# Gated graph mixing, two routed expert layers and an LSTM between

A Trainium2 kernel in raw Bass, and a series of changes to it. Each change is traced through the code, then its result is given.

The kernel is written in raw engine streams that only semaphores order: SP loads and stores, PE multiplies, ACT and DVE work on tiles, and Pool finishes most first-layer layer-norm statistics and issues the indirect DMAs. X holds 64 tiles of 128 tokens, treated as NA = 8 groups, NG = 16 four-tile blocks and two halves of NH = 32 tiles. The first layer normalises and mixes each group, then computes router logits block by block through bank 6, `part_sb` and bank 7. For each half, DVE turns the logits into destinations, Pool scatters rows into `sorted_in`, the expert stage writes `sorted_out`, and Pool gathers back into XN. A graph and LSTM stage follows, and then a second routed layer, in which Pool scatters rows of `XR` into `expert_in` and expert results into `expert_out`.

## The inputs

The reference program's inputs, by name, type and shape:

~~~text
x: float32 [32, 256, 128]
adj: float32 [256, 256]
L0_gnn_bias_in: float32 [256, 128]
L0_gnn_bias_out: float32 [256, 128]
L0_gnn_gate_w_in: float32 [128, 1]
L0_gnn_gate_b_in: float32 [256, 1]
L0_gnn_gate_w_out: float32 [128, 1]
L0_gnn_gate_b_out: float32 [256, 1]
L0_gnn_loop_gate: float32 [128, 1]
L0_ffn_W1: float32 [128, 512]
L0_ffn_b1: float32 [512]
L0_ffn_Wg: float32 [512, 8]
L0_ffn_bg: float32 [8]
L0_ffn_Wd: float32 [8, 512, 128]
L0_ffn_bd: float32 [8, 128]
L1_gnn_Wg0: float32 [128, 128]
L1_gnn_bg0: float32 [128]
L1_gnn_Wg1: float32 [128, 128]
L1_gnn_bg1: float32 [128]
L1_gnn_Wih: float32 [4, 512, 128]
L1_gnn_Whh: float32 [4, 512, 128]
L1_gnn_bih: float32 [4, 512]
L1_gnn_bhh: float32 [4, 512]
L1_ffn_router_w: float32 [8, 128]
L1_ffn_w1: float32 [8, 341, 128]
L1_ffn_w2: float32 [8, 128, 341]
L1_ffn_w3: float32 [8, 341, 128]
~~~

## The kernel

This version passes the check below. Parts that the changes do not touch are left out, as marked.

~~~python
from contextlib import ExitStack, contextmanager
import concourse.bass as bass
from concourse import mybir
P = 128
F32 = mybir.dt.float32
I32 = mybir.dt.int32
U32 = mybir.dt.uint32
ALU = mybir.AluOpType
ACT = mybir.ActivationFunctionType
AX_X = mybir.AxisListType.X
PE_ENGINE = mybir.EngineType.PE
DVE_ENGINE = mybir.EngineType.DVE
SP_ENGINE = mybir.EngineType.SP
LN_EPS = 1e-5
RSQRT_MAGIC = 0x5F3759DF
TOPK_EPS = 1e-9
BANK = 512
QUAD = 32
def bcast(ap, axis, n):
    v = ap.unsqueeze(axis)
    shape = list(v.shape)
    shape[axis] = n
    return v.broadcast_to(shape)
class HiddenSems:
    def __init__(self, tr, xt, h, act, lg):
        self.tr, self.xt, self.h, self.act, self.lg = tr, xt, h, act, lg
class RouteSems(HiddenSems):
    def __init__(self, xn, tr, xt, h, act, lg, st, flat, ranks, ranks_sb, mask, tiles):
        super().__init__(tr, xt, h, act, lg)
        self.xn, self.st = xn, st
        self.flat, self.ranks, self.ranks_sb, self.mask, self.tiles = flat, ranks, ranks_sb, mask, tiles
@contextmanager
def pairs(eng, first, end):
    with eng.Fori(0, (end - first) // 2) as h:
        yield 2 * h + first
def build(nc, x, adj_t, bias_io, gate_w, gate_b, w1, b1, wg, bg, wd, bd, g0_w, g0_b, g1_w, g1_b, wih_t, whh_t, bih, bhh,
          router_t, up_t, down_t, out):
    TOK, D = x.shape
    NTILE = TOK // P
    N = adj_t.shape[0]
    MC = N // P
    E = router_t.shape[1]
    HID = w1.shape[1]
    KH = HID // P
    UP = up_t.shape[2] // 2
    KU = -(-UP // P)
    HC = UP // KU
    MAX_SKIP = wih_t.shape[0]
    GATES = 4
    assert D == P and E == 8 and MC == 2 and MAX_SKIP == 4 and HC * KU == UP
    HALVES = 2
    NH = NTILE // HALVES
    NSLOT0 = -(-(NH + E - 1) // 4) * 4
    NSLOT1 = -(-(2 * NH + E - 1) // 8) * 8
    with ExitStack() as ctx:
        def sb(name, shape, dt=F32):
            return ctx.enter_context(nc.sbuf_tensor("sb_" + name, shape, dt))
        def sem(name):
            return ctx.enter_context(nc.semaphore(name))
        DR = D + 4
        sorted_in = [nc.dram_tensor(f"sorted_in{h}", [NSLOT0 * P, D], F32, kind="Internal").ap() for h in range(HALVES)]
        sorted_out = [nc.dram_tensor(f"sorted_out{h}", [NSLOT0 * P, D], F32, kind="Internal").ap() for h in range(HALVES)]
        expert_in = [nc.dram_tensor(f"expert_in{h}", [NSLOT1 * P, DR], F32, kind="Internal").ap() for h in range(HALVES)]
        PADS = HALVES * NSLOT1 * P
        expert_out = nc.dram_tensor("expert_out", [PADS + 2 * TOK, D], F32, kind="Internal").ap()
        X = sb("X", [P, NTILE, D])
# ... lines 67 to 69 left out
        XN = R1[:, :].rearrange("p (t d) -> p t d", d=D)
        XR = R1[:, 0:NH * DR].rearrange("p (t d) -> p t d", d=DR)
        xn = [sb(f"xn{u}", [P, 8, D]) for u in range(2)]
        XS = sb("XS", [P, 2 * 8 * DR])
# ... lines 74 to 92 left out
        BIG = sb("BIG", [P, 4 * 2 * UP + E * KU * D])
# ... lines 94 to 107 left out
        ST = sb("ST", [P, NTILE, 6])
        MEAN = sb("MEAN", [P, NTILE])
        RSTD = sb("RSTD", [P, NTILE])
# ... lines 111 to 114 left out
        LG = sb("LG", [P, NTILE, E])
        NMR = sb("NMR", [P, NTILE])
        GT = sb("GT", [P, NTILE])
# ... lines 118 to 122 left out
        bank = [ctx.enter_context(nc.psum_tensor(f"bank{i}", [P, BANK], F32)) for i in range(8)]
# ... lines 124 to 133 left out
        NX = 8
# ... lines 135 to 158 left out
        WA_ALL, WB_ALL, W_ALL = 16 * len(loads_a), 16 * len(loads_b), 16 * len(loads_w)
        NA = NTILE // 8
# ... lines 161 to 165 left out
        LN_BATCHES = ((0, 1), (1, 4), (4, 8))
        GATE_BATCHES = ((0, 1), (1, 4), (4, 6), (6, 8))
        def gate_bank(g):
            return 6 if batch_of(g, GATE_BATCHES) == 1 else 7
        def batch_of(g, batches):
            return [g < end for first, end in batches].index(True)
# ... lines 172 to 176 left out
        ZW = 8 * D
# ... lines 178 to 183 left out
        def link(eng, ins):
            ins.then_inc(dve_step, 1)
            n_dve[0] += 1
            eng.wait_ge(dve_step, n_dve[0])
        def route_sems(tag):
            return RouteSems(*(sem(f"{tag}_{n}") for n in (
                "normed", "transposed", "copied", "hidden", "gelu", "logits", "staged",
                "softmax", "ranks", "ranks_copied", "mask", "tiles")))
        rb, rd = route_sems("b1"), route_sems("d1")
        b1_part, b1_part_sb = sem("b1_partial"), sem("b1_partial_sb")
        NG = NTILE // 4
        Ht = [view(R2, u * KH * BANK, KH, BANK) for u in range(2)]
        EH = E * NH
        part_sb = [view(R2, 2 * KH * BANK + 8 * EH + u * BANK, BANK) for u in range(2)]
        class RouteSpace:
            def __init__(self, region, at):
                self.oh = [view(region, at + k * EH, E, NH) for k in range(2)]
                self.mask, self.tot, self.cum, self.rank, self.w1, self.w2 = (
                    view(region, at + k * EH, E, NH) for k in range(2, 8))
                self.tcmp = view(region, at, NSLOT1, E)
        space = {(0, 0): RouteSpace(R2, 2 * KH * BANK), (0, 1): RouteSpace(R2, 2 * KH * BANK),
                 (1, 0): RouteSpace(XS, 0), (1, 1): RouteSpace(R2, 2 * KH * BANK)}
        small = sb("small", [P, 6, E])
        wts = sb("wts", [P, 4, NH])
        dest_f = sb("dest_f", [P, 2, NH])
        te = sb("te", [P, HALVES, NSLOT1])
        def by_token(v):
            return v.rearrange("p e t -> p (e t)").rearrange("p (t e) -> p t e", e=E)
        def flat(v):
            return v.rearrange("p e t -> p (e t)")
        s_scat = {l: [sem(f"{'bd'[l]}_scattered{h}") for h in range(HALVES)] for l in range(2)}
        first_in = [sem(f"b_first_scattered{i}") for i in range(2)]
        s_gath = [sem(f"b_gathered{i}") for i in range(NX)]
        b2_in = [sem("b2_in0"), sem("b2_in1")]
        b2_tr, b2_xt, b2_h, b2_act, b2_y, b2_yo = (sem("b2_" + n) for n in "tr xt h act y yo".split())
        r2 = HiddenSems(b2_tr, b2_xt, b2_h, b2_act, b2_y)
        nsd, nsg = sem("d1_norm_step"), sem("g_norm_step")
        b2_out = [sem("b2_out0"), sem("b2_out1")]
        NB2 = HALVES * NSLOT0 // 4
        xs = [view(XS, u * 8 * D, 8, D) for u in range(2)]
        yb = [view(R3, u * BANK, 4, D) for u in range(2)]
# ... lines 225 to 227 left out
        F = R2
        WK = NH * P
# ... lines 230 to 246 left out
        RING = 8
# ... lines 248 to 255 left out
        NF = NH // 8
# ... lines 257 to 260 left out
        GH = NH // MC
# ... lines 262 to 264 left out
        for p, parts in ((1, 8), (2, 4), (3, 4), (4, 2)):
            nw = N // p
            edges = [nw * i // parts for i in range(parts + 1)]
            for i in range(0, parts, 2):
                for t in range(p):
                    for s in range(2):
                        lstm_steps.append((p, t, s, edges[i + s], edges[i + s + 1] - edges[i + s]))
        NL = len(lstm_steps)
        assert all(cw * GH <= BANK for p, t, s, w0, cw in lstm_steps)
        SCATTER_STEP = 8
        def nodes_of(p, t, w0, cw):
            first = w0 * p + t
            return Fn[:, first:first + (cw - 1) * p + 1:p, :]
        def gates_of(t):
            return (0, 2, 1, 3) if t > 0 else (0, 2, 3)
        gates_before, sums_before = [0], [0]
        for step in lstm_steps:
            gates_before.append(gates_before[-1] + len(gates_of(step[1])))
            sums_before.append(sums_before[-1] + (step[1] > 0))
# ... lines 284 to 311 left out
        def wait_from(eng, semaphore, value):
            if not (isinstance(value, int) and value == 0):
                eng.wait_ge(semaphore, value)
# ... lines 315 to 321 left out
        def known_below(g, n):
            return isinstance(g, int) and g < n
        NGH = NG // HALVES
        NXH = NX // HALVES
# ... lines 326 to 329 left out
        def _(sp):
            for g in range(NX):
                sp.dma_start(X[:, 8 * g:8 * g + 8, :],
                             x.rearrange("(t p) d -> p t d", p=P)[:, 8 * g:8 * g + 8, :]).then_inc(x_in[g], 16)
                if g == 0:
                    for dst, src in loads_a:
                        sp.dma_start(dst, src).then_inc(wa_in, 16)
            for dst, src in loads_b:
                sp.dma_start(dst, src).then_inc(wb_in, 16)
            for dst, src in loads_w:
                sp.dma_start(dst, src).then_inc(w_in, 16)
            sp.wait_ge(zero_ready, 1)
            sp.wait_ge(w_in, W_ALL)
            for rows in sorted_in + expert_in:
                zv = rows.rearrange("(p n) d -> p (n d)", p=P)
                n = zv.shape[1]
                for i in range(0, n, ZW):
                    sp.dma_start(zv[:, i:min(i + ZW, n)], zero[:, 0:min(ZW, n - i)]).then_inc(zeroed, 16)
            def rows_of(rows, g, n):
                return rows[bass.ds(g * (n * P), n * P), :].rearrange("(t p) d -> p t d", p=P)
            def b2_store(g, k, u):
                half = b2_half[1]
                sp.wait_ge(b2_yo, g + 1)
                sp.dma_start(rows_of(sorted_out[half], g - half * B2H, 4), yb[u]).then_inc(b2_out[u], 16)
            def b2_load(g, u):
                half = b2_half[0]
                if not known_below(g, 2):
                    sp.wait_ge(b2_tr, g - 1)
                sp.dma_start(xs[u][:, 0:4, :], rows_of(sorted_in[half], g - half * B2H, 4)).then_inc(b2_in[u], 16)
            b2_half = [0, 0]
            def b2_both(g, k, u):
                b2_load(g, u)
                b2_store(g - 2, k - 1, u)
            for i in range(2):
                sp.wait_ge(first_in[i], 8 * NH)
            sp.wait_ge(a_t1, NA)
            b2_load(0, 0)
            b2_load(1, 1)
            for half in range(HALVES):
                first = half * B2H
                if half > 0:
                    sp.wait_ge(s_scat[0][half], 16 * NH)
                    b2_half[0] = half
                    for g in range(first, first + 2):
                        b2_both(g, g // 2, g % 2)
# ... lines 375 to 384 left out
            def d2_load(g):
                half, u = g // D2H, g % 2
                if g >= 2:
                    sp.wait_ge(d2_tr, g - 1)
                    sp.wait_ge(d2_meta, g - 1)
                sp.dma_start(xe[u], rows_of(expert_in[half], g - half * D2H, 8)).then_inc(d2_in[u], 16)
            def d2_weights(g):
                tile_list = tile_e[:, :, :].rearrange("a h s -> a (h s)")
# ... lines 393 to 395 left out
                for j in range(8):
                    if g > 0:
                        sp.wait_ge(d2_h, 8 * g - 7 + j)
                    elif j == 4:
                        sp.wait_ge(l_g, HALVES * gates_before[NL])
                    sp.dma_start(wst[j], up_t[bass.ds(er[j], 1), :, :].rearrange("a p n -> p (a n)")).then_inc(d2_up_in[j], 16)
            def d3_load(half):
                sp.wait_ge(s_scat[1][HALVES - 1], 32 * NH)
                for i in range(RING):
                    sp.wait_ge(d2_out[i], 128 * len(range(i, (half + 1) * D2H, RING)))
# ... lines 406 to 411 left out
            def d3_store(half):
                for i in range(NF):
                    g = half * NF + i
                    sp.wait_ge(d3_x, 2 * g + 2)
                    sp.dma_start(out.rearrange("(t p) d -> p t d", p=P)[:, 8 * g:8 * g + 8, :],
                                 X[:, 8 * g:8 * g + 8, :]).then_inc(out_sem, 16)
            sp.wait_ge(rd.tiles, 1)
            d2_weights(0)
            sp.wait_ge(s_scat[1][0], 32 * NH)
            d2_load(0)
            d2_load(1)
            for g in range(1, ND2):
                if g + 1 < ND2:
                    if g + 1 == D2H:
                        sp.wait_ge(s_scat[1][1], 32 * NH)
                    d2_load(g + 1)
                d2_weights(g)
# ... lines 429 to 436 left out
        def _(pool):
            def step(ins):
                ins.then_inc(pool_step, 1)
                n_pool[0] += 1
                pool.wait_ge(pool_step, n_pool[0])
# ... lines 442 to 458 left out
            pool.iota(iota_s[:, :], [[1, NSLOT1]], base=0, channel_multiplier=0,
                      allow_small_or_imprecise_dtypes=True).then_inc(const_ready, 1)
            def ln_finish(lo, hi, negated, done):
                me, ve, mo, vo = (ST[:, lo:hi, i] for i in (1, 2, 4, 5))
                s, d, v, t = (ln_p[:, i, 0:hi - lo] for i in range(4))
                guess = ln_pi[:, 0:hi - lo]
                pool.tensor_tensor(s, me, mo, ALU.add)
                pool.tensor_tensor(d, me, mo, ALU.subtract)
                step(pool.tensor_tensor(v, ve, vo, ALU.add))
                pool.tensor_scalar(MEAN[:, lo:hi], s, 0.5, None, ALU.mult)
                pool.tensor_scalar(v, v, 1.0 / D, LN_EPS, ALU.mult, ALU.add)
                step(pool.tensor_scalar(d, d, 0.5, None, ALU.mult))
                step(pool.tensor_tensor(d, d, d, ALU.mult))
                step(pool.tensor_tensor(v, v, d, ALU.add))
                step(pool.tensor_scalar(guess, v.bitcast(I32), -0.5, float(RSQRT_MAGIC), ALU.mult, ALU.add))
                y = guess.bitcast(F32)
                for i in range(3):
                    step(pool.tensor_tensor(t, y, y, ALU.mult))
                    step(pool.tensor_tensor(t, t, v, ALU.mult))
                    step(pool.tensor_scalar(t, t, -0.5, 1.5, ALU.mult, ALU.add))
                    ins = pool.tensor_tensor(RSTD[:, lo:hi], y, t, ALU.mult)
                    if i < 2 or negated:
                        step(ins)
                    y = RSTD[:, lo:hi]
                if negated:
                    step(pool.tensor_tensor(t, MEAN[:, lo:hi], RSTD[:, lo:hi], ALU.mult))
                    ins = pool.tensor_scalar(NMR[:, lo:hi], t, -1.0, None, ALU.mult)
                ins.then_inc(done, 1)
            for first, end in LN_BATCHES:
                pool.wait_ge(a_st, end)
                ln_finish(8 * first, 8 * end, True, a_ln)
            for g in range(1, NA - 1):
                pool.wait_ge(a_st2, g + 1)
                ln_finish(8 * g, 8 * g + 8, False, a_rstd)
            def scatter(layer, half, r, K):
                pool.wait_ge(r.tiles, half + 1)
                if half == 0:
                    pool.wait_ge(zeroed, ZEROS)
                rows, src = (sorted_in, XN[:, half * NH:(half + 1) * NH, :]) if layer == 0 else (expert_in, XR)
                for t in range(half * NH, (half + 1) * NH):
                    if (layer, half) == (0, 0) and t >= 2:
                        pool.wait_ge(first_in[t % 2], 16 * (t // 2))
                    if (layer, half) == (0, 1):
                        pool.wait_ge(b2_h, KH * 2 + 7 * (t - NH) // 8)
                    elif (layer, half) == (1, 0):
                        pool.wait_ge(l_h, NL + SCATTER_STEP + (NL - 1 - SCATTER_STEP) * t // NH)
                    for k in range(K):
                        pool.indirect_dma_start(
                            out=rows[half], out_offset=bass.IndirectOffsetOnAxis(ap=dest_i[:, k, t:t + 1], axis=0),
                            in_=src[:, t - half * NH, :], in_offset=None).then_inc(
                                first_in[t % 2] if (layer, half) == (0, 0) else s_scat[layer][half], 16)
            def gather(half):
                done = (half + 1) * B2H
                pool.wait_ge(b2_out[0], 16 * (done - done // 2))
                pool.wait_ge(b2_out[1], 16 * (done // 2))
                if half == 0:
                    for i in range(2):
                        pool.wait_ge(first_in[i], 8 * NH)
                else:
                    pool.wait_ge(s_scat[0][half], 16 * NH)
                for t in range(half * NH, (half + 1) * NH):
                    i = t - half * NH
                    if half == 0:
                        pool.wait_ge(b2_h, KH * (B2H + 1) + 7 * i // 8)
                    elif i < 3 * NGH:
                        pool.wait_ge(c1_h, i // 3 + 1)
                    else:
                        pool.wait_ge(l_h, i - 3 * NGH + 1)
                    pool.indirect_dma_start(
                        out=XN[:, t, :], out_offset=None, in_=sorted_out[half],
                        in_offset=bass.IndirectOffsetOnAxis(ap=dest_i[:, 0, t:t + 1], axis=0)).then_inc(s_gath[t // 8], 16)
            def rows_home(i):
                pool.wait_ge(d2_yo, i + 1)
                pool.indirect_dma_start(
                    out=expert_out, out_offset=bass.IndirectOffsetOnAxis(ap=slot_row[:, i:i + 1], axis=0),
                    in_=yd[i // 8 % RING][:, i % 8, :], in_offset=None).then_inc(d2_out[i // 8 % RING], 16)
            for half in range(HALVES):
                scatter(0, half, rb, 1)
            for half in range(HALVES):
                gather(half)
            scatter(1, 0, rd, 2)
            def rows_in(i):
                t, k = NH + i // 2, i % 2
                pool.indirect_dma_start(
                    out=expert_in[1], out_offset=bass.IndirectOffsetOnAxis(ap=dest_i[:, k, t:t + 1], axis=0),
                    in_=XR[:, t - NH, :], in_offset=None).then_inc(s_scat[1][1], 16)
            pool.wait_ge(rd.tiles, HALVES)
            n_in = n_home = 0
            for slot in range(2 * NH + 8 * ND2):
                pool.wait_ge(d2_h, min(8 + 2 * slot // 3, 8 * ND2))
                if slot % 4 < 3 and n_in < 2 * NH:
                    rows_in(n_in)
                    n_in += 1
                else:
                    rows_home(n_home)
                    n_home += 1
        @block.scalar
        def _(act):
            def copy_xt(r, g, u):
                act.wait_ge(r.tr, g + 1)
                act.activation(xt[u][:, 0:BANK], bank[u][:, :], ACT.Copy).then_inc(r.xt, 1)
            act.wait_ge(wa_in, WA_ALL)
            def z_norm(g):
                act.wait_ge(a_ln, batch_of(g, LN_BATCHES) + 1)
                for t in range(8 * g + 4, 8 * g + 8):
                    ins = act.activation(XN[:, t, :], X[:, t, :], ACT.Identity, scale=RSTD[:, t:t + 1], bias=NMR[:, t:t + 1])
                ins.then_inc(z_xn2, 1)
# ... lines 566 to 571 left out
            def z_tanh(i):
                first, end = GATE_BATCHES[i]
                act.wait_ge(z_zb, i + 1)
                act.activation(th[:, 8 * first:8 * end, :], zb[:, 8 * first:8 * end, :], ACT.Tanh, scale=0.5).then_inc(z_th, 1)
            def a_gated(g, first, end):
                if first == 0:
                    act.wait_ge(z_s, batch_of(g, GATE_BATCHES) + 1)
                    if g > 0:
                        act.wait_ge(a_t1, g)
                for j in range(first, end):
                    t = 8 * g + j % 8
# ... lines 583 to 603 left out
            def b1_copy(b):
                act.wait_ge(rb.tr, b + 1)
                act.activation(xt[b // 2 % 2][:, b % 2 * BANK:(b % 2 + 1) * BANK], bank[b % 2][:, :], ACT.Copy).then_inc(rb.xt, 1)
            def b1_gelu(b, c):
                act.wait_ge(rb.h, KH * b + c + 1)
                if c == 0 and b >= 2:
                    act.wait_ge(b1_part, b - 1)
                act.activation(Ht[b % 2][:, c, :], bank[2 + c % 2][:, :], ACT.Gelu, bias=b1_sb[:, c:c + 1]).then_inc(rb.act, 1)
            def b1_part_copy(b):
                act.wait_ge(b1_part, b + 1)
                if b >= 2:
                    act.wait_ge(rb.lg, b - 1)
                act.activation(part_sb[b % 2], bank[6][:, :], ACT.Copy).then_inc(b1_part_sb, 1)
            def route_copies(layer, r, half):
                w = space[layer, half]
                act.wait_ge(r.ranks, half + 1)
                act.activation(flat(w.rank), bank[1][:, 0:EH], ACT.Copy)
                act.activation(flat(w.tot), bank[1][:, EH:2 * EH], ACT.Copy).then_inc(r.ranks_sb, 1)
            def route_exp(layer, r, half):
                w = space[layer, half]
                act.wait_ge(r.flat, 2 * half + 1)
                act.activation(w.w1, w.w2, ACT.Exp).then_inc(r.flat, 1)
# ... lines 626 to 736 left out
        def _(pe):
            tile_list = tile_e[:, :, :].rearrange("a h s -> a (h s)")
            def load_experts(first, n):
                _, r = nc.values_load_multi_w_load_instructions(
                    tile_list[0:1, bass.ds(first, n)], engines=[PE_ENGINE], min_val=0, max_val=E - 1,
                    skip_runtime_bounds_check_because="clamped to the last expert where it is computed")
                return r
# ... lines 744 to 748 left out
            def z_transposes(g):
                for h in range(2):
                    pe.wait_ge((z_xn, z_xn2)[h], g + 1)
                    if g > 0:
                        pe.wait_ge(z_xt, 2 * g - 1 + h)
                    if g >= 4:
                        pe.wait_ge(rb.xt, 2 * ((g - 4) // 2) + h + 1)
                    for j in range(4):
                        tr = pe.transpose(bank[h][:, j * P:(j + 1) * P], XN[:, 8 * g + 4 * h + j, :], ident[:, :])
                    tr.then_inc(z_tr, 1)
# ... lines 759 to 764 left out
            def a_mix(g, nch):
                xv = XN[:, 8 * g:8 * g + 8, :].rearrange("p (b c) d -> p b c d", c=MC)
                pe.wait_ge(z_xn, g + 1)
                pe.wait_ge(z_xn2, g + 1)
                if g > 0:
                    pe.wait_ge(a_mul, g)
                for m in range(MC):
                    mm = pe.matmul(bank[4 + nch][:, :].rearrange("p (b d) -> p b d", d=D),
                                   adj_sb[:, m, nch * P:(nch + 1) * P], xv[:, :, m, :],
                                   start=(m == 0), stop=(m == MC - 1))
                mm.then_inc(a_mixed, 1)
            z_transposes(0)
            for nch in range(MC):
# ... lines 778 to 794 left out
            def hidden(r, g, u):
                pe.wait_ge(r.xt, g + 1)
                for c in range(KH):
                    if not known_below(g, 1):
                        pe.wait_ge(r.act, KH * (g - 1) + c + 1)
                    pe.matmul(bank[2 + c][:, :], w1_sb[:, c * P:(c + 1) * P], xt[u][:, 0:BANK],
                              start=True, stop=True).then_inc(r.h, 1)
            def rank(layer, r, half):
                m = flat(space[layer, half].mask)
                pe.wait_ge(r.mask, half + 1)
                pe.matmul(bank[1][:, 0:EH], before[:, :], m, start=True, stop=True)
                pe.matmul(bank[1][:, EH:2 * EH], ones[:, :], m, start=True, stop=True).then_inc(r.ranks, 1)
            def b1_transposes(b):
                pe.wait_ge(rb.xn, b // 2 + 1)
                pe.wait_ge(z_xt, min(8 + 4 * (b // 2), 2 * NA) - 1 + b % 2)
                if b >= 2:
                    pe.wait_ge(rb.xt, b - 1)
# ... lines 812 to 814 left out
            def b1_up(b, c):
                n = KH * b + c
                if c == 0:
                    pe.wait_ge(rb.xt, b + 1)
                if n >= 2:
                    pe.wait_ge(rb.act, n - 1)
                pe.matmul(bank[2 + c % 2][:, :], w1_sb[:, c * P:(c + 1) * P], xt[b // 2 % 2][:, b % 2 * BANK:(b % 2 + 1) * BANK],
                          start=True, stop=True).then_inc(rb.h, 1)
            def b1_partial(b):
                if b > 0:
                    pe.wait_ge(b1_part_sb, b)
                else:
                    pe.wait_ge(z_zb, 2)
                for c in range(KH):
                    pe.wait_ge(rb.act, KH * b + c + 1)
                    mm = pe.matmul(bank[6][c * QUAD:(c + 1) * QUAD, :], wg_sb[:, c, :], Ht[b % 2][:, c, :],
                                   start=True, stop=True, tile_position=(0, c * QUAD))
                mm.then_inc(b1_part, 1)
            def b1_logits(b):
                pe.wait_ge(b1_part_sb, b + 1)
                if b > 0:
                    pe.wait_ge(rb.st, b)
                if b in (0, 2):
                    pe.wait_ge(z_zb, 3 + b // 2)
                for j in range(4):
                    mm = pe.matmul(bank[7][:, j * E:(j + 1) * E], part_sb[b % 2][:, j * P:(j + 1) * P], pick[:, :],
                                   start=True, stop=True)
                mm.then_inc(rb.lg, 1)
            pe.wait_ge(wb_in, WB_ALL)
            pe.wait_ge(bga_ready, 1)
            for b in range(2):
                b1_transposes(b)
            for p in range(NA):
                b = 2 * p
                b1_up(b, 0)
                if p == NA // HALVES:
                    b1_partial(b - 1)
                if p + 2 < NA:
                    a_mix(p + 2, 0)
                b1_up(b, 1)
                if p == NA // HALVES:
                    b1_logits(b - 1)
                if p + 2 < NA:
                    a_mix(p + 2, 1)
                if p < 2:
                    z_transposes(4 + b)
                b1_up(b, 2)
                if p > 0 and p != NA // HALVES:
                    b1_partial(b - 1)
                b1_up(b, 3)
                if p > 0 and p != NA // HALVES:
                    b1_logits(b - 1)
                if p == 1:
                    pe.wait_ge(rb.st, b)
                if p < 2:
                    z_products(4 + b)
                    z_transposes(5 + b)
                b1_up(b + 1, 0)
                b1_up(b + 1, 1)
                b1_partial(b)
# ... lines 875 to 888 left out
            b1_logits(NG - 1)
            pe.wait_ge(rb.xt, NG)
            pe.wait_ge(a_mul, NA)
            pe.wait_ge(rb.st, NG)
            pe.wait_ge(w_in, W_ALL)
            transposes4(0, 0, r2, xs, (b2_in[0], 16))
            def b2_pe(g, k, u, first, last):
                hidden(r2, g, u)
                if first:
                    rank(0, rb, HALVES - 1)
                    pe.wait_ge(rb.ranks_sb, HALVES)
                    pe.wait_ge(rb.tiles, 1)
                if not last:
                    transposes4(g + 1, 1 - u, r2, xs, (b2_in[1 - u], 16 * (k + (1 if u == 0 else 2))))
# ... lines 903 to 905 left out
                for c in range(KH):
                    pe.wait_ge(b2_act, KH * g + c + 1)
                    for j in range(4):
                        mm = pe.matmul(bank[6 + u][:, j * P:(j + 1) * P], Ht[u][:, c, j * P:(j + 1) * P],
# ... lines 910 to 913 left out
            for half in range(HALVES):
                if half == 0:
                    pe.wait_ge(b2_yo, NB2)
                def turn(g0, h0):
# ... lines 918 to 924 left out
                    for u in range(2):
                        pe.wait_ge(c1_axc, g0 + u + 1)
                        pe.matmul(bank[4 * u + 1][:, :], g0_sb[:, :], axt[u], start=True, stop=True).then_inc(c1_h, 1)
                    for u in range(2):
                        pe.wait_ge(c1_hr, g0 + u + 1)
# ... lines 930 to 1016 left out
            def d2_pe(g, k, u, first, last):
# ... lines 1018 to 1027 left out
                if last:
                    er = load_experts(8 * g + 6, 2)
                    for j in (6, 7):
                        d2_down(8 * g + j, j, er[j - 6], False)
            pe.wait_ge(rd.tiles, 1)
            pe.wait_ge(up_in, 16 * KU)
            d2_transposes(0, 0, 1)
# ... lines 1035 to 1037 left out
        def _(dve):
            def L(ins):
                link(dve, ins)
            def ln_finish(lo, hi):
                me, ve, mo, vo = (ST[:, lo:hi, i] for i in (1, 2, 4, 5))
                s, d, v, t = (ln_t[:, i, 0:hi - lo] for i in range(4))
                dve.tensor_tensor(s, me, mo, ALU.add)
                dve.tensor_tensor(d, me, mo, ALU.subtract)
                L(dve.tensor_tensor(v, ve, vo, ALU.add))
                dve.tensor_scalar(MEAN[:, lo:hi], s, 0.5, None, ALU.mult)
                dve.tensor_scalar(v, v, 1.0 / D, LN_EPS, ALU.mult, ALU.add)
                L(dve.tensor_tensor(d, d, d, ALU.mult))
                L(dve.scalar_tensor_tensor(v, d, 0.25, v, ALU.mult, ALU.add))
                guess = ln_i[:, 0:hi - lo]
                L(dve.tensor_scalar(guess, v.bitcast(I32), -0.5, float(RSQRT_MAGIC), ALU.mult, ALU.add))
                y = guess.bitcast(F32)
                for i in range(3):
                    L(dve.tensor_tensor(t, y, y, ALU.mult))
                    L(dve.scalar_tensor_tensor(t, t, -0.5, v, ALU.mult, ALU.mult))
                    L(dve.scalar_tensor_tensor(RSTD[:, lo:hi], t, 1.5, y, ALU.add, ALU.mult))
                    y = RSTD[:, lo:hi]
            def normalise(g, n, dst, done, step_sem, count):
                dve.tensor_tensor(dst, X[:, bass.ds(g * n, n), :], bcast(MEAN[:, bass.ds(g * n, n)], 2, D),
                                  ALU.subtract).then_inc(step_sem, 1)
                dve.wait_ge(step_sem, count + 1)
                dve.tensor_tensor(dst, dst, bcast(RSTD[:, bass.ds(g * n, n)], 2, D), ALU.mult).then_inc(done, 1)
            def z_stats(g):
                dve.wait_ge(x_in[g], 16)
                for t in range(8 * g, 8 * g + 8):
                    ins = dve.bn_stats(ST[:, t, :], X[:, t, :])
                ins.then_inc(a_st, 1)
            def norm_tiles(first, end, done):
                for t in range(first, end):
                    ins = dve.tensor_scalar(XN[:, t, :], X[:, t, :], MEAN[:, t:t + 1], RSTD[:, t:t + 1], ALU.subtract, ALU.mult)
                ins.then_inc(done, 1)
            def z_norm(g):
                dve.wait_ge(a_ln, batch_of(g, LN_BATCHES) + 1)
                norm_tiles(8 * g, 8 * g + 4, z_xn)
            def z_gate(i):
                first, end = GATE_BATCHES[i]
                lo, hi, n = 8 * first, 8 * end, 8 * (end - first)
                dve.wait_ge(z_z, end)
                dve.tensor_tensor(zb[:, lo:hi, :].rearrange("p (b c) k -> p b c k", c=MC),
                                  bank[gate_bank(first)][:, 3 * lo:3 * hi].rearrange("p (b c k) -> p b c k", c=MC, k=3),
                                  bcast(gb_sb[:, :, :], 1, n // MC), ALU.add).then_inc(z_zb, 1)
                dve.wait_ge(z_th, i + 1)
                dve.tensor_scalar(sg[:, lo:hi, :], th[:, lo:hi, :], 0.5, 0.5, ALU.mult, ALU.add).then_inc(z_s, 1)
                dve.wait_ge(z_s, i + 1)
                dve.tensor_tensor(us[:, lo:hi], sg[:, lo:hi, 0], sg[:, lo:hi, 1], ALU.add).then_inc(z_us, 1)
            def a_bias(g):
                dve.wait_ge(z_us, batch_of(g, GATE_BATCHES) + 1)
                dve.wait_ge(a_c2, g + 1)
                for j in range(8):
                    ins = dve.scalar_tensor_tensor(t1[:, j, :], bias_sb[:, j % MC, 0, :], sg[:, 8 * g + j, 0:1], q2[:, j, :],
                                                   ALU.mult, ALU.add)
                ins.then_inc(a_qs, 1)
            def a_sum(g):
                dve.wait_ge(a_mixed, MC * g + MC)
                dve.wait_ge(a_qs, g + 1)
                for j in range(8):
                    ins = dve.scalar_tensor_tensor(t1[:, j, :], bank[4 + j % MC][:, j // MC * D:(j // MC + 1) * D],
                                                   us[:, 8 * g + j:8 * g + j + 1], t1[:, j, :], ALU.mult, ALU.add)
                ins.then_inc(a_mul, 1)
            def a_finish(g):
                dve.wait_ge(a_mul, g + 1)
                dve.wait_ge(a_c3, g + 1)
                dve.tensor_tensor(t1, t1, q3, ALU.add).then_inc(a_t1, 1)
                dve.wait_ge(a_t1, g + 1)
                xv = X[:, 8 * g:8 * g + 8, :]
                dve.scalar_tensor_tensor(xv, t1, 0.0, xv, ALU.max, ALU.add).then_inc(a_x, 1)
                dve.wait_ge(a_x, g + 1)
                for t in range(8 * g, 8 * g + 8):
                    ins = dve.bn_stats(ST[:, t, :], X[:, t, :])
                ins.then_inc(a_st2, 1)
            def b1_norm(g):
                if g in (0, NA - 1):
                    dve.wait_ge(a_st2, g + 1)
                    ln_finish(8 * g, 8 * g + 8)
                else:
                    dve.wait_ge(a_rstd, g)
                norm_tiles(8 * g, 8 * g + 8, rb.xn)
            def b1_store(b):
                dve.wait_ge(rb.lg, b + 1)
                dve.tensor_tensor(LG[:, 4 * b:4 * b + 4, :], bank[7][:, 0:4 * E].rearrange("p (j e) -> p j e", e=E),
                                  bcast(bg_sb[:, :], 1, 4), ALU.add).then_inc(rb.st, 1)
            dve.wait_ge(const_ready, 1)
            z_stats(0)
            z_stats(1)
            z_stats(2)
            z_norm(0)
            for g in range(3, 6):
                z_stats(g)
            dve.wait_ge(wa_in, WA_ALL)
            z_gate(0)
            z_stats(6)
            z_stats(7)
            for g in range(1, 4):
                z_norm(g)
            a_bias(0)
            a_sum(0)
            a_finish(0)
            dve.wait_ge(wb_in, WB_ALL)
            dve.wait_ge(row_sums, 1)
            dve.tensor_scalar(bga_sb[:, :], bank[3][:, 0:N], g0b_sb[:, 0:1], None, ALU.mult).then_inc(bga_ready, 1)
            b1_norm(0)
            z_norm(4)
            z_norm(5)
            z_gate(1)
            a_bias(1)
            a_sum(1)
            a_finish(1)
            half_now = [0]
            def norm_rows(r, g, u, ns):
                normalise(g, 4, xn[u][:, 0:4, :], r.xn, ns, 2 * g)
                dve.wait_ge(r.xn, g + 1)
                dve.tensor_copy(XR[:, bass.ds(4 * (g - half_now[0] * NGH), 4), 0:D], xn[u][:, 0:4, :]).then_inc(ns, 1)
            def route(r, half, ns):
                g0 = half * NGH
                for g in range(g0, g0 + 2):
# ... lines 1157 to 1168 left out
            class Places:
                def __init__(self, layer, half, r, K, nslot):
                    self.w, self.half, self.r, self.K, self.nslot = space[layer, half], half, r, K, nslot
                    self.lo, self.hi = half * NH, (half + 1) * NH
                def begin(self):
                    w, r, half = self.w, self.r, self.half
                    lg = LG[:, self.lo:self.hi, :]
                    top, key, e_of_t = wts[:, 0, :], wts[:, 1, :], "p e t -> p t e"
                    dve.wait_ge(r.st, (half + 1) * NGH)
                    L(dve.tensor_reduce(top, lg, AX_X, ALU.max))
                    dve.tensor_tensor(by_token(w.w2), lg, bcast(top, 2, E), ALU.subtract).then_inc(r.flat, 1)
                    lg_e = lg.rearrange("p t e -> p e t")
                    for k in range(self.K):
                        if k == 1:
                            L(dve.scalar_tensor_tensor(w.cum, w.oh[0], -3e38, lg_e, ALU.mult, ALU.add))
                            lg_e = w.cum
                            L(dve.tensor_reduce(top, w.cum.rearrange(e_of_t), AX_X, ALU.max))
                        L(dve.tensor_tensor(w.oh[k], lg_e, bcast(top, 1, E), ALU.is_equal))
                        L(dve.tensor_tensor(w.oh[k], w.oh[k], bcast(rank_e[:, :], 2, NH), ALU.mult))
                        L(dve.tensor_reduce(key, w.oh[k].rearrange(e_of_t), AX_X, ALU.max))
                        if k == 0 and self.K == 2:
                            dve.tensor_scalar(wts[:, 2, :], key, -1.0, float(E), ALU.mult, ALU.add)
                        L(dve.tensor_tensor(w.oh[k], bcast(rank_e[:, :], 2, NH), bcast(key, 1, E), ALU.is_equal))
                    if self.K == 2:
                        ins = dve.tensor_tensor(w.mask, w.oh[0], w.oh[1], ALU.add)
                    else:
                        ins = dve.tensor_copy(w.mask, w.oh[0])
                    ins.then_inc(r.mask, 1)
# ... lines 1197 to 1238 left out
                def finish(self):
# ... lines 1240 to 1245 left out
                    tl = tile_e[:, :, :].rearrange("a h s -> a (h s)")[:, half * nslot:(half + 1) * nslot]
                    dve.tensor_copy(tl, te[:, half, 0:nslot]).then_inc(self.r.tiles, 1)
                    dve.wait_ge(self.r.tiles, half + 1)
                def part(self, i):
                    if i == 0:
                        self.weights()
                    elif i == 1:
                        self.counts()
                    elif i == 2:
                        self.places()
                    elif i == 3:
                        self.finish()
            in_b = [Places(0, half, rb, 1, NSLOT0) for half in range(HALVES)]
            assert NH <= NL - 3 and HALVES == 2
            in_d = [Places(1, half, rd, 2, NSLOT1) for half in range(HALVES)]
            for p in range(NA):
                if p > 0:
                    b1_store(2 * p - 2)
                if p == NA // HALVES + 1:
                    for i in range(3):
                        in_b[0].part(i)
                if p + 1 < NA:
                    b1_norm(p + 1)
                if p == NA // HALVES:
                    b1_store(2 * p - 1)
                    in_b[0].begin()
                if p == NA // HALVES + 1:
                    in_b[0].part(3)
                if p + 2 < NA:
                    a_bias(p + 2)
                    a_sum(p + 2)
                if p > 0 and p != NA // HALVES:
                    b1_store(2 * p - 1)
                if p == 0:
                    z_norm(6)
                    z_norm(7)
                if p + 2 < NA:
                    a_finish(p + 2)
                if p < 2:
                    z_gate(2 + p)
            b1_store(NG - 2)
            b1_store(NG - 1)
            in_b[1].begin()
            dve.wait_ge(w_in, W_ALL)
            L(dve.tensor_tensor(lb_sb[:, :], bih_sb[:, :], bhh_sb[:, :], ALU.add))
            def b3_tile(t):
                if t % 8 == 0:
                    dve.wait_ge(s_gath[t // 8], 16 * 8)
                dve.scalar_tensor_tensor(X[:, t, :], XN[:, t, :], GT[:, t:t + 1], X[:, t, :], ALU.mult,
                                         ALU.add).then_inc(b3_x, 1)
# ... lines 1296 to 1299 left out
            def b3_finish(half):
                dve.wait_ge(b3_t, (half + 1) * NH)
                ln_finish(half * NH, (half + 1) * NH)
# ... lines 1303 to 1323 left out
            for half in range(HALVES):
                def turn(g0, h0):
# ... lines 1326 to 1328 left out
                    for u in range(2):
                        dve.wait_ge(c1_h, g0 + u + 1)
                        wait_from(dve, c1_hr, g0)
                        dve.tensor_tensor(hb[u].rearrange("p (b n) -> p b n", n=N),
# ... lines 1333 to 1342 left out
                for n, (p, t, s, w0, cw) in enumerate(lstm_steps):
# ... lines 1344 to 1350 left out
                    else:
                        dve.tensor_tensor(gi, gi, gg, ALU.mult).then_inc(l_ig, 1)
                        dve.wait_ge(l_act, seen + 3)
                        dve.tensor_tensor(gf, gf, cc, ALU.mult).then_inc(l_ig, 1)
                        dve.wait_ge(l_ig, 2 * (half * sums_before[NL] + sums_before[n]) + 2)
                        dve.tensor_tensor(cc, gi, gf, ALU.add).then_inc(l_c, 1)
                    dve.wait_ge(l_act, seen + len(gates_of(t)))
                    dve.wait_ge(l_tc, steps0 + n + 1)
                    if t == p - 1:
                        dve.tensor_tensor(nodes_of(p, t, w0, cw), go.rearrange("p (w b) -> p w b", b=GH),
                                          tc.rearrange("p (w b) -> p w b", b=GH), ALU.mult).then_inc(l_h, 1)
                    else:
                        dve.tensor_tensor(hst[s][:, 0:c], go, tc, ALU.mult).then_inc(l_h, 1)
# ... lines 1364 to 1437 left out
def layouts(i):
    import numpy as np
    c = np.ascontiguousarray
    N = i["adj"].shape[0]
    E, H, C = i["L1_ffn_w1"].shape
# ... lines 1443 to 1462 left out
def kernel(**inputs):
# ... lines 1464 to 1469 left out
    aps = [nc.dram_tensor(name, a.shape, mybir.dt.from_np(a.dtype), kind="ExternalInput").ap()
           for name, a in arrays.items()]
    out = nc.dram_tensor("out", arrays["x"].shape, F32, kind="ExternalOutput").ap()
# ... lines 1473 to 1476 left out
~~~

## The check

Each version is built for the chip and then run in the instruction-level simulator with its race detector on. The run must end, and the outputs must be finite and agree with the reference within bounds. A version can fail by a data race (a PSUM bank conflict among them), a semaphore race, a deadlock, NaN or inf, wrong values, a read of memory that it has not written, or a refusal by the build. The simulator fills memory that was never written with NaN and refuses most reads of bytes that still belong to an earlier tile.

## Change 1, to the kernel above

~~~diff
--- before.py
+++ after.py
@@ -212,7 +212,6 @@
         def flat(v):
             return v.rearrange("p e t -> p (e t)")
         s_scat = {l: [sem(f"{'bd'[l]}_scattered{h}") for h in range(HALVES)] for l in range(2)}
-        first_in = [sem(f"b_first_scattered{i}") for i in range(2)]
         s_gath = [sem(f"b_gathered{i}") for i in range(NX)]
         b2_in = [sem("b2_in0"), sem("b2_in1")]
         b2_tr, b2_xt, b2_h, b2_act, b2_y, b2_yo = (sem("b2_" + n) for n in "tr xt h act y yo".split())
@@ -360,8 +359,7 @@
             def b2_both(g, k, u):
                 b2_load(g, u)
                 b2_store(g - 2, k - 1, u)
-            for i in range(2):
-                sp.wait_ge(first_in[i], 8 * NH)
+            sp.wait_ge(s_scat[0][0], 16 * NH)
             sp.wait_ge(a_t1, NA)
             b2_load(0, 0)
             b2_load(1, 1)
@@ -496,8 +494,6 @@
                     pool.wait_ge(zeroed, ZEROS)
                 rows, src = (sorted_in, XN[:, half * NH:(half + 1) * NH, :]) if layer == 0 else (expert_in, XR)
                 for t in range(half * NH, (half + 1) * NH):
-                    if (layer, half) == (0, 0) and t >= 2:
-                        pool.wait_ge(first_in[t % 2], 16 * (t // 2))
                     if (layer, half) == (0, 1):
                         pool.wait_ge(b2_h, KH * 2 + 7 * (t - NH) // 8)
                     elif (layer, half) == (1, 0):
@@ -505,17 +501,12 @@
                     for k in range(K):
                         pool.indirect_dma_start(
                             out=rows[half], out_offset=bass.IndirectOffsetOnAxis(ap=dest_i[:, k, t:t + 1], axis=0),
-                            in_=src[:, t - half * NH, :], in_offset=None).then_inc(
-                                first_in[t % 2] if (layer, half) == (0, 0) else s_scat[layer][half], 16)
+                            in_=src[:, t - half * NH, :], in_offset=None).then_inc(s_scat[layer][half], 16)
             def gather(half):
                 done = (half + 1) * B2H
                 pool.wait_ge(b2_out[0], 16 * (done - done // 2))
                 pool.wait_ge(b2_out[1], 16 * (done // 2))
-                if half == 0:
-                    for i in range(2):
-                        pool.wait_ge(first_in[i], 8 * NH)
-                else:
-                    pool.wait_ge(s_scat[0][half], 16 * NH)
+                pool.wait_ge(s_scat[0][half], 16 * NH)
                 for t in range(half * NH, (half + 1) * NH):
                     i = t - half * NH
                     if half == 0:
~~~

The change replaces the two alternating first_in semaphores with s_scat[0][0] for the first layer's first-half scatter, and drops the waits that kept at most two of its DMAs in flight. Two things are to be checked: whether every wait on s_scat[0][0] asks for the full total of its increments, and whether the scatter's reads of XN and dest_i are ordered without the per-tile waits.

`scatter(0, 0, rb, 1)` issues one indirect DMA for each of NH = 32 tiles, each with `.then_inc(s_scat[layer][half], 16)`, so s_scat[0][0] ends at 512. SP waits for `16 * NH` before `b2_load(0, 0)`, and `gather` waits for `16 * NH` with half 0; both ask for 512. The Trainium skill, in "DMA: Bandwidth & Descriptors", states that only a full count shows that all data landed. 512 cannot be reached while any engine of the 32 DMAs is outstanding, so both waits are exact.

The removed waits counted only the scatter's own earlier DMAs. Tiles 0 and 1 had none, and tile 2 asked only about tile 0, so they never spoke of the writers of XN or dest_i. That order is in `pool.wait_ge(r.tiles, half + 1)`. `finish` raises it after `places`, and `begin` has waited for rb.st at 8, the stores of blocks 0 to 7, whose logits come from XN tiles 0 to 31. Those tiles are next written by `gather(0)`, behind the count of 512.

Verdict: it passes the check.

Result: the version passed the check.

## Change 2, on top of change 1

~~~diff
--- before.py
+++ after.py
@@ -527,22 +527,10 @@
                 scatter(0, half, rb, 1)
             for half in range(HALVES):
                 gather(half)
-            scatter(1, 0, rd, 2)
-            def rows_in(i):
-                t, k = NH + i // 2, i % 2
-                pool.indirect_dma_start(
-                    out=expert_in[1], out_offset=bass.IndirectOffsetOnAxis(ap=dest_i[:, k, t:t + 1], axis=0),
-                    in_=XR[:, t - NH, :], in_offset=None).then_inc(s_scat[1][1], 16)
-            pool.wait_ge(rd.tiles, HALVES)
-            n_in = n_home = 0
-            for slot in range(2 * NH + 8 * ND2):
-                pool.wait_ge(d2_h, min(8 + 2 * slot // 3, 8 * ND2))
-                if slot % 4 < 3 and n_in < 2 * NH:
-                    rows_in(n_in)
-                    n_in += 1
-                else:
-                    rows_home(n_home)
-                    n_home += 1
+            for half in range(HALVES):
+                scatter(1, half, rd, 2)
+            for i in range(8 * ND2):
+                rows_home(i)
         @block.scalar
         def _(act):
             def copy_xt(r, g, u):
~~~

The change replaces the Pool loop that interleaved rows_in with rows_home under d2_h waits by two scatter calls for the second layer, followed by all rows_home calls. Two things are to be checked: whether rd.tiles can reach HALVES before any rows_home raises d2_out, and whether rd.tiles alone orders the second half's XR and dest_i writes before scatter reads them.

In the version it starts from, Pool stands at `pool.wait_ge(rd.tiles, HALVES)` after `scatter(1, 0, rd, 2)` and ahead of every `rows_home`. Both increments of rd.tiles therefore already came without any d2_out. `scatter(1, 1, rd, 2)` opens with `pool.wait_ge(r.tiles, half + 1)`, the same count of 2 at the same spot. It matches neither per-tile condition, so its 64 DMAs issue without further waits and give s_scat[1][1] the 1024 that SP awaits as `32 * NH`. Then `rows_home(i)` runs for the same 8 * ND2 values in the same order, each behind its own `d2_yo` wait. No circle arises.

The 64 DMAs read `dest_i[:, k, t:t + 1]` and `XR[:, t - half * NH, :]`, the same operands in the same order as `rows_in`. `norm_rows` writes XR on DVE ahead of the routing. `begin` for the second half waits for rd.st at 16, `places` precedes `finish`, and `finish` raises rd.tiles to 2. The dropped d2_h waits count PE products on expert rows, not writers of XR or dest_i, so the remaining wait carries the order.

Verdict: it passes the check.

Result: the version passed the check.

## Change 3, on top of change 2

~~~diff
--- before.py
+++ after.py
@@ -494,10 +494,6 @@
                     pool.wait_ge(zeroed, ZEROS)
                 rows, src = (sorted_in, XN[:, half * NH:(half + 1) * NH, :]) if layer == 0 else (expert_in, XR)
                 for t in range(half * NH, (half + 1) * NH):
-                    if (layer, half) == (0, 1):
-                        pool.wait_ge(b2_h, KH * 2 + 7 * (t - NH) // 8)
-                    elif (layer, half) == (1, 0):
-                        pool.wait_ge(l_h, NL + SCATTER_STEP + (NL - 1 - SCATTER_STEP) * t // NH)
                     for k in range(K):
                         pool.indirect_dma_start(
                             out=rows[half], out_offset=bass.IndirectOffsetOnAxis(ap=dest_i[:, k, t:t + 1], axis=0),
@@ -508,13 +504,6 @@
                 pool.wait_ge(b2_out[1], 16 * (done // 2))
                 pool.wait_ge(s_scat[0][half], 16 * NH)
                 for t in range(half * NH, (half + 1) * NH):
-                    i = t - half * NH
-                    if half == 0:
-                        pool.wait_ge(b2_h, KH * (B2H + 1) + 7 * i // 8)
-                    elif i < 3 * NGH:
-                        pool.wait_ge(c1_h, i // 3 + 1)
-                    else:
-                        pool.wait_ge(l_h, i - 3 * NGH + 1)
                     pool.indirect_dma_start(
                         out=XN[:, t, :], out_offset=None, in_=sorted_out[half],
                         in_offset=bass.IndirectOffsetOnAxis(ap=dest_i[:, 0, t:t + 1], axis=0)).then_inc(s_gath[t // 8], 16)
~~~

The change removes the per-tile waits on b2_h, c1_h and l_h from scatter and gather, so each issues its DMAs once its opening waits pass. Two things are to be checked: whether gather's opening waits on b2_out and s_scat order its writes of XN after all earlier uses of those bytes, and whether rd.tiles alone makes XR and dest_i ready for the second layer's scatter.

`gather(0)` waits for b2_out[0] and b2_out[1] at 80 each. The 40 slots of sorted_out[0] are ten four-tile stores, five on each semaphore, and the change leaves these waits as they were. It also waits for s_scat[0][0] at 512, all 32 scatter DMAs; `gather(1)` asks for 160, 160 and the 512 of s_scat[0][1]. Each scatter reads XN after `rb.tiles`. That count follows `begin`'s wait for rb.st at 8 or 16, hence the logits, hence the transposes of those XN tiles. So the landed scatter is the last first-layer use of the tiles that gather overwrites, and sorted_out is complete. The removed b2_h, c1_h and l_h waits counted PE hidden products and DVE LSTM results, not readers of these bytes.

For the second layer, `norm_rows` copies into XR on DVE before the routing that ends in `finish`. `begin` waits for rd.st at 8 for half 0 and 16 for half 1, `part` runs `places` ahead of `finish`, and `finish` raises rd.tiles. `scatter(1, half, rd, 2)` opens by waiting for half + 1. The dropped l_h count followed LSTM steps that write through `nodes_of` and `hst`, so XR and dest_i lose no order.

Verdict: it passes the check.

Result: the version passed the check.

## Change 4, on top of change 1

~~~diff
--- before.py
+++ after.py
@@ -360,7 +360,6 @@
                 b2_load(g, u)
                 b2_store(g - 2, k - 1, u)
             sp.wait_ge(s_scat[0][0], 16 * NH)
-            sp.wait_ge(a_t1, NA)
             b2_load(0, 0)
             b2_load(1, 1)
             for half in range(HALVES):
@@ -485,7 +484,7 @@
             for first, end in LN_BATCHES:
                 pool.wait_ge(a_st, end)
                 ln_finish(8 * first, 8 * end, True, a_ln)
-            for g in range(1, NA - 1):
+            for g in range(1, NA):
                 pool.wait_ge(a_st2, g + 1)
                 ln_finish(8 * g, 8 * g + 8, False, a_rstd)
             def scatter(layer, half, r, K):
@@ -494,6 +493,8 @@
                     pool.wait_ge(zeroed, ZEROS)
                 rows, src = (sorted_in, XN[:, half * NH:(half + 1) * NH, :]) if layer == 0 else (expert_in, XR)
                 for t in range(half * NH, (half + 1) * NH):
+                    if (layer, half) == (0, 0) and t >= 2:
+                        pool.wait_ge(s_scat[0][0], 16 * (t - 1))
                     if (layer, half) == (0, 1):
                         pool.wait_ge(b2_h, KH * 2 + 7 * (t - NH) // 8)
                     elif (layer, half) == (1, 0):
~~~

The change drops SP's a_t1 wait, extends the Pool's ln_finish loop to the last group, and adds a per-tile s_scat[0][0] wait to the first scatter. Two things are to be checked: whether the Pool's and b1_norm's accesses to MEAN and RSTD for group NA - 1 are ordered, and whether s_scat[0][0] at 16 * (t - 1) identifies the landed DMAs with another in flight.

The Pool loop now covers g = 7, so after `pool.wait_ge(a_st2, g + 1)` at 8 Pool's `ln_finish` writes MEAN[:, 56:64] and RSTD[:, 56:64]. On DVE, `b1_norm(7)` still takes the branch `if g in (0, NA - 1):`, waits for the same a_st2 at 8 and runs its own `ln_finish(8 * g, 8 * g + 8)` on the same columns. The last a_st2 increment comes from `a_finish(7)` at p = 5, and `b1_norm(7)` runs at p = 6, after `b1_store(10)`. From that one event both engines proceed independently. Pool's `ln_finish` waits for nothing DVE does later, and DVE does not wait for a_rstd at 7. The two writes of MEAN are unordered, and `norm_tiles` can read an RSTD that Pool's iterations are still refining.

The scatter's new wait is a second fault. At t = 2 it asks for 16 while tiles 0 and 1 both add 16 to s_scat[0][0], so the count identifies neither DMA. Pool's stream runs its `ln_finish` loop before entering `scatter`, so Pool's side of the conflict on MEAN comes first.

Verdict: it fails with a data race.

Result: the version failed with a data race.

~~~text
RaceCondition: Single-core race (core 0)
WRITE(sb_MEAN) without proper synchronization with prior op WRITE(sb_MEAN) which is DVE instruction #433, but this WRITE is only synchronized with DVE instructions through #428.
Prior Instruction I-14117 : DVE TensorScalarPtr wait:S[dve_step]>=39 out=[dt.float32@sb_MEAN_set+56:[[64, 128], [1, 8]]] in=[dt.float32@sb_ln_t_set:[[256, 128], [1, 8]], 0.5] op0=AluOpType.mult reverse0=False op1=AluOpType.bypass reverse1=False apply_transpose=False is_tensor_scalar_addr=False is_scalar_tensor_tensor=False is_tensor_tensor_scan=False negate_second_output=False 
[cut]
~~~

## Change 5, to the kernel above

~~~diff
--- before.py
+++ after.py
@@ -852,17 +852,15 @@
                 if p + 2 < NA:
                     a_mix(p + 2, 0)
                 b1_up(b, 1)
-                if p == NA // HALVES:
-                    b1_logits(b - 1)
                 if p + 2 < NA:
                     a_mix(p + 2, 1)
                 if p < 2:
                     z_transposes(4 + b)
                 b1_up(b, 2)
-                if p > 0 and p != NA // HALVES:
+                if p > 0:
                     b1_partial(b - 1)
                 b1_up(b, 3)
-                if p > 0 and p != NA // HALVES:
+                if p > 0:
                     b1_logits(b - 1)
                 if p == 1:
                     pe.wait_ge(rb.st, b)
~~~

The change moves b1_logits(b - 1) at p equal to NA // HALVES to the later place used for other p, and lets b1_partial(b - 1) run at its later place for that p too. Two things are to be checked: whether PE can reach both calls without needing ACT or DVE work queued behind waits on b1_part or rb.lg, and whether Ht, bank[6] and part_sb keep block b - 1's data until their reads.

The call `if p == NA // HALVES:` with `b1_partial(b - 1)` after `b1_up(b, 0)` lies above the hunk and stays. At p = 4 PE runs `b1_partial(7)` there and, with the guard now `p > 0`, runs it again after `b1_up(8, 2)`. `b1_up(8, 2)` and `b1_up(8, 3)` wait for rb.act at 33 and 34. `b1_gelu(8, c)` itself asks for rb.h, and at c = 0 for b1_part at 7, not for rb.lg, so both late calls carry no demand on `b1_store(7)`.

The first call's last matmul brings b1_part to 8, which lets ACT's `b1_part_copy(7)` read all of bank[6] once rb.lg is 6. The second call's waits, b1_part_sb at 7 and rb.act at 29 to 32, were already met for the first. Its c = 0 matmul writes partitions 0 to 31 of bank[6], and neither wait covers ACT's copy of block 7. `b1_up(8, 2)` just before it reaches ACT only through `b1_gelu(8, 0)`, and no printed wait puts that copy ahead of it.

"PSUM — Partial Sum Buffer" in the Trainium skill calls a PE write beside an ACT read of one bank and quadrant a collision. The surplus increment would also let `b1_part_copy(8)` start before block 8's partial.

Verdict: it fails with a data race.

Result: the version failed with a data race.

~~~text
PsumBankConflict: PSUM bank conflict (core 0): Activation READ(bank6) and the earlier PE WRITE(bank6) both use PSUM bank 6, partitions 0-31, and nothing orders them: the earlier instruction is PE instruction #294 and engine Activation is only synchronized with PE instructions through #287. Two engines may not access one 2048-byte PSUM bank within the same 32-partition quadrant at the same time, reads included and whether or not their bytes overlap (here partitions 0-31 on PE and 0-127 on Activation): the bank is one single-ported RAM per partition and the hardware does not arbitrate. On trn2 the NEFF runs to completion and NRT reports TRAINIUM_NC_ERROR_TYPE_PSUM_COLLISION (NRT_EXEC_COMPLETED_WITH_ERR, code 1004), a colliding read can return corrupted data and a colliding Activation or DVE write is mostly dropped; measured for every pairing of a PE write, an Activation read or write and a DVE read or write in one block, clean across quadrants and across banks. Order the two with a semaphore wait, or put them on different banks. (neuron-cc's scheduler fences such pairs, in a pass concourse does not run; Tile serializes the accesses to each PSUM bank.)
[cut]
~~~

## Change 6, on top of change 1

~~~diff
--- before.py
+++ after.py
@@ -494,10 +494,6 @@
                     pool.wait_ge(zeroed, ZEROS)
                 rows, src = (sorted_in, XN[:, half * NH:(half + 1) * NH, :]) if layer == 0 else (expert_in, XR)
                 for t in range(half * NH, (half + 1) * NH):
-                    if (layer, half) == (0, 1):
-                        pool.wait_ge(b2_h, KH * 2 + 7 * (t - NH) // 8)
-                    elif (layer, half) == (1, 0):
-                        pool.wait_ge(l_h, NL + SCATTER_STEP + (NL - 1 - SCATTER_STEP) * t // NH)
                     for k in range(K):
                         pool.indirect_dma_start(
                             out=rows[half], out_offset=bass.IndirectOffsetOnAxis(ap=dest_i[:, k, t:t + 1], axis=0),
@@ -508,13 +504,6 @@
                 pool.wait_ge(b2_out[1], 16 * (done // 2))
                 pool.wait_ge(s_scat[0][half], 16 * NH)
                 for t in range(half * NH, (half + 1) * NH):
-                    i = t - half * NH
-                    if half == 0:
-                        pool.wait_ge(b2_h, KH * (B2H + 1) + 7 * i // 8)
-                    elif i < 3 * NGH:
-                        pool.wait_ge(c1_h, i // 3 + 1)
-                    else:
-                        pool.wait_ge(l_h, i - 3 * NGH + 1)
                     pool.indirect_dma_start(
                         out=XN[:, t, :], out_offset=None, in_=sorted_out[half],
                         in_offset=bass.IndirectOffsetOnAxis(ap=dest_i[:, 0, t:t + 1], axis=0)).then_inc(s_gath[t // 8], 16)
~~~

The change removes the b2_h, c1_h and l_h waits inside the tile loops of scatter and gather, leaving the interleaved rows_in and rows_home loop as it is. Two things are to be checked: whether the remaining b2_out and s_scat waits order gather's accesses to sorted_out and XN, and whether rb.tiles and rd.tiles alone order scatter's reads of XN, XR and dest_i after their writes.

The 40 slots of sorted_out[0] are written by ten four-tile stores that alternate between b2_out[0] and b2_out[1], so each gains 80. `gather(0)` waits for 80 on both, and `gather(1)` for 160 on both, and the change leaves those waits as they were, so every row it reads has landed. Gather also waits for all 32 scatter DMAs of its half, 512 on s_scat[0][half]. Those DMAs read the very XN tiles that gather overwrites, and they start after rb.tiles, which follows the logits of those tiles and so PE's transposes of them. Each gather DMA writes its own tile, and `b3_tile` awaits the full 128 on s_gath.

`scatter(0, half, rb, 1)` keeps its wait for rb.tiles at half + 1. `part` runs `places` before `finish` raises that count, and `begin` has waited for rb.st at 8 or 16. `scatter(1, 0, rd, 2)` likewise waits for rd.tiles at 1, behind the `norm_rows` copies into XR and behind rd.st at 8. The removed b2_h and l_h thresholds counted PE products and LSTM steps, not writes of XN, XR or dest_i. `rows_in` still stands behind rd.tiles at HALVES.

Verdict: it passes the check.

Result: the version passed the check.
